# A change to a kernel

A Trainium2 kernel in Tile. Each change is traced through the code before it is run; then its result is given, and at the end why.

## The inputs

From the reference program:

~~~python
kernel_name = 'mk_sandwich_d1_jaxref_r4_75e187'
~~~

The reference program's inputs, by name, type and shape:

~~~text
L0_attn_hidden_states: float32 [8, 512, 1024]
L0_attn_Wq: float32 [1024, 1024]
L0_attn_Wk: float32 [1024, 1024]
L0_attn_Wv: float32 [1024, 1024]
L0_attn_Wo: float32 [1024, 1024]
L0_ffn_weight: float32 [1024, 1024]
L0_ffn_bias: float32 [1024]
L0_ffn_lora_A: float32 [3, 16, 1024]
L0_ffn_lora_B: float32 [3, 1024, 16]
L0_ffn_lora_start_indices: int32 [4]
~~~

## The kernel

This version passes the check below. Parts that the changes do not touch are left out, as marked.

~~~python
from collections import defaultdict
from contextlib import ExitStack
import concourse.bass as bass
import concourse.tile as tile
from concourse import mybir
from concourse.bass import ts
from concourse.masks import make_identity
from concourse._compat import with_exitstack
F32 = mybir.dt.float32
I32 = mybir.dt.int32
AF = mybir.ActivationFunctionType
ALU = mybir.AluOpType
PSUM = bass.MemoryType.PSUM
DRAM = bass.MemoryType.DRAM
P = 128
B, S, E = 8, 512, 1024
HEADS, HD = 16, 64
NT = S // P
NK = E // P
NH = NK // 2
HT = S // 2
NG = 2
HALF = 512
# ... lines 24 to 27 left out
ALL = slice(None)
PRODUCTS = [
    ("L11", "R11", "a"),
    ("S2", "T2", "b"),
    ("S1", "T1", "c"),
    ("S3", "T3", "b"),
    ("L12", "R21", "a"),
    ("L22", "T4", "d"),
    ("S4", "R22", "c"),
]
NP = len(PRODUCTS)
GROUPS = {
    "P1": ("L11", "R11", "A"),
    "P2": ("L12", "R21", "c11"),
    "P3": ("S4", "R22", "A"),
    "P4": ("L22", "T4", "c21"),
    "P5": ("S1", "T1", "c22"),
    "P6": ("S2", "T2", "U"),
    "P7": ("S3", "T3", "c12"),
# ... lines 47 to 49 left out
SUB = 256
SUBS = {
    "P1": ("L11", "R11", "a"),
    "P2": ("L12", "R21", "a"),
    "P3": ("S4", "R22", "c"),
    "P4": ("L22", "T4", "d"),
    "P5": ("S1", "T1", "c"),
    "P6": ("S2", "T2", "b"),
    "P7": ("S3", "T3", "b"),
}
SLOTS = ["P6", "P1", "P3", "P5", "P4", "P7", "P2"]
QK = {"P1": "A", "P2": "B", "P6": "D", "P7": "E", "P4": "F", "P5": "D", "P3": "E"}
ACCS = {"a": 1, "b": 2, "c": 2, "d": 1}
SLOT_L = {"L11": 0, "L12": 1, "S3": 2, "L22": 3, "S1": 4, "S2": 5, "S4": 6}
SLOT_R = {"R11": 0, "R21": 1, "T3": 2, "R22": 3, "T1": 4, "T2": 5, "T4": 6}
# ... lines 65 to 70 left out
class Product:
# ... lines 72 to 84 left out
    def drain(self, n):
# ... lines 86 to 89 left out
        elif n == 2:
            add(self._tmp("u2"), t["p1"], "b")
        elif n == 4:
            add(t["p1"], t["p1"], "b")
            add(self.dest(1, 1), t["p1"], "c")
        elif n == 5:
            nc.scalar.copy(self.dest(0, 0), acc["a"])
        elif n == 6:
            add(self.dest(1, 0), t["p1"], "d")
        elif n == 7:
            add(self.dest(0, 1), t["u2"], "c")
@with_exitstack
def sandwich_kernel(
# ... lines 103 to 105 left out
    wqk: bass.AP,
    wv: bass.AP,
    wo: bass.AP,
    wf: bass.AP,
    lora_a: bass.AP,
    lora_b: bass.AP,
    bias: bass.AP,
    starts: bass.AP,
    rope: bass.AP,
    lora_idx: bass.AP,
    out: bass.AP,
):
    nc = tc.nc
    ctx.enter_context(tc.manual_schedule())
    const = ctx.enter_context(tc.tile_pool(name="const", bufs=1))
    dram = ctx.enter_context(tc.tile_pool(name="dram", bufs=1, space=DRAM))
    ident = const.tile([P, P], F32, name="ident")
    make_identity(nc, ident)
    eps = const.tile([P, 1], F32, name="eps")
    nc.gpsimd.memset(eps, EPS)
    eps_sd = const.tile([P, 1], F32, name="eps_sd")
    attn = [dram.tile([P, NG, 2, 7, 2, P], F32, name=f"attn_{b}") for b in range(B)]
    x1d = [dram.tile([P, NT, E], F32, name=f"x1_{b}") for b in range(B)]
    x1t = [dram.tile([P, NT, NK, P], F32, name=f"x1t_{b}") for b in range(B)]
# ... lines 130 to 136 stand in the diff
        got = []
        for e in evs:
            if isinstance(e, tuple) and e[0] == "pe":
                got.append(e[1]())
        if filler:
            filler()
        got = iter(got)
        for e in evs:
            if not isinstance(e, tuple):
                e()
            elif e[0] == "post":
                e[1](next(got))
    def at(tick, fn, kind=None):
        events[tick].append((kind, fn) if kind else fn)
    def run_rest():
        for k in sorted(events):
            run(k, None)
        assert not events, sorted(events)
    N2 = len(GROUPS) * NP
    env = {}
    LW = {"wv": {}, "wo": {}, "wf": {}}
    RX = {}
# ... lines 159 to 184 stand in the diff
        g, h = int(n[1]) - 1, int(n[2]) - 1
        open_right(pool, q, n)
        if q < B:
            nc.sync.dma_start(out=RX[q, n], in_=attn[q][:, g, h])
            return
        src = x1t[q - B]
        nc.sync.dma_start(
            out=RX[q, n][:, 0:4].rearrange("p (t k) c n -> p t (k c n)", t=2),
            in_=src[:, 2 * h : 2 * h + 2, ts(g, NH), :].rearrange("p t k n -> p t (k n)"),
        )
    def sub_right(q, n, eng):
        t = RX[q, n]
        for out, x, y in SUM_R:
            eng.tensor_tensor(t[:, out], t[:, x], t[:, y], op=ALU.subtract)
    def sum_right(pool, q, n, eng, part=slice(0, 3)):
        x, y = {"T1": ("R12", "R11"), "T2": ("R22", "T1"), "T4": ("R21", "T2"), "T3": ("R22", "R12")}[n]
        if (q, n) in RX:
            pass
        elif n == "T3":
            RX[q, n] = RX[q, "R12"]
        else:
            open_right(pool, q, n)
        for c in (slice(0, 2), slice(2, 4), slice(4, 7))[part]:
            eng.tensor_tensor(RX[q, n][:, c], RX[q, x][:, c], RX[q, y][:, c], op=ALU.subtract)
    def next_roles():
        old = dict(role)
        for new, was in (("R11", "R11"), ("R21", "R21"), ("R12", "T4"), ("R22", "T1"),
                         ("T1", "R12"), ("T2", "T2"), ("T4", "R22")):
# ... lines 213 to 217 left out
    class Group:
        def __init__(self, q, g):
            self.q, self.name = q, f"{q}_{g}"
            self.L, self.R, self.tag = GROUPS[g]
            self.W = LW["wv" if q < 0 else "wo" if q < B else "wf"]
            self.lora = LORA.get(g) if q >= B else None
            self.acc, self.t, self.opened = {}, {}, False
        def product(self, p):
            l, r, a = SUBS[p]
            first = a not in self.acc
            if first:
                self.acc[a] = env["acc"].tile(
                    [P, SUB], F32, tag=a, bufs=ACCS[a], name=f"acc{a}_{self.name}"
                )
            acc = self.acc[a]
            left, right = self.W[self.L], RX[self.q, self.R]
            for k in range(2):
                nc.tensor.matmul(
                    acc, lhsT=right[:, SLOT_R[r], k, :], rhs=left[:, SLOT_L[l], k, :],
                    start=(first and k == 0), stop=True, skip_group_check=True,
                )
            if self.lora and p in LORA_SUB:
                half, cols = self.lora
                i, c = LORA_SUB[p]
                nc.tensor.matmul(
                    acc, lhsT=hts[self.q - B][:, cols[c], :],
                    rhs=env["lb"][:, half * HALF + i * SUB : half * HALF + (i + 1) * SUB],
                    start=False, stop=True, skip_group_check=True,
                )
        def dest(self, i, j):
# ... lines 248 to 250 left out
            return C[self.q, self.tag][:, j, ts(i, SUB)]
        def drain(self, p):
            acc, t = self.acc, self.t
            add = lambda out, x, a: nc.vector.tensor_tensor(out, acc[a], x, op=ALU.add)
            if p == "P1":
                for n, k in (("p1", 1), ("u2", 2)):
                    t[n] = env["tmp"].tile([P, SUB], F32, tag=n, bufs=k, name=f"{n}_{self.name}")
                nc.scalar.copy(t["p1"], acc["a"])
                add(t["u2"], t["p1"], "b")
            elif p == "P7":
# ... lines 261 to 263 left out
            elif p == "P2":
                nc.scalar.copy(self.dest(0, 0), acc["a"])
            elif p == "P3":
                add(self.dest(0, 1), t["u2"], "c")
    def combine(q, out, x, y, eng):
        for j in (ALL,) if eng is nc.vector else (0, 1):
            eng.tensor_tensor(C[q, out][:, j], C[q, x][:, j], C[q, y][:, j], op=ALU.add)
    COMBINE = (
        (18, nc.vector, "c11", "c11", "A"), (38, nc.gpsimd, "c21", "c21", "c12"),
        (45, nc.vector, "U", "U", "A"), (46, nc.vector, "c22", "c22", "U"),
        (47, nc.gpsimd, "c21", "c21", "U"), (48, nc.vector, "c12", "c12", "c22"),
        (52, nc.vector, "c22", "c22", "A"),
    )
    def products(q0, count, order):
        cur, before, todo = None, None, None
        def fill(q, g, p):
            nonlocal cur, before, todo
# ... lines 281 to 287 left out
            if todo:
                todo[0].drain(todo[1])
            todo = (group, name) if group else None
        for n in range(count * N2 + 4):
            q, m = divmod(n, N2)
            g, p = divmod(m, NP)
            run(n, lambda q=q, g=g, p=p: fill(q0 + q, g, p))
    ln = {}
    def stats(key, srcs, step):
        small = env["small"]
        if step == 0:
            ln[key] = small.tile([P, 2, 6], F32, tag="bnst", name=f"bn_{key}")
        if step < 2:
            nc.vector.bn_stats(ln[key][:, step, :], srcs[step])
        if step == 1:
# ... lines 303 to 305 left out
        if step == 2:
# ... lines 307 to 310 left out
        if step == 3:
# ... lines 312 to 317 left out
    def norm(key, dst, src):
        rs, nb = ln[key]
        nc.scalar.activation(dst, src, AF.Identity, bias=nb, scale=rs)
    stay, operands, early, psum = ExitStack(), ExitStack(), ExitStack(), ExitStack()
    right = lambda to, name, bufs=1: to.enter_context(
        tc.tile_pool(name=name, bufs=bufs, side="right")
# ... lines 324 to 327 left out
    gvp, wvp, wvl = (right(operands, name) for name in ("gv", "wv", "wvl"))
    ps_p = env["acc"] = psum.enter_context(tc.tile_pool(name="ps_p0", bufs=1, space=PSUM))
    ps_t = psum.enter_context(tc.tile_pool(name="ps_t0", bufs=2, space=PSUM))
    xp = early.enter_context(tc.tile_pool(name="xp", bufs=4))
    chp = early.enter_context(tc.tile_pool(name="ch0", bufs=1))
    xs = {}
    dve, pool = nc.vector, nc.gpsimd
    def load_x(b, t):
        xs[b, t] = xp.tile([P, E], F32, tag="x", name=f"x_{b}_{t}")
        nc.sync.dma_start(out=xs[b, t], in_=x[b, ts(t, P), :])
    def stats_x(b, t, step):
        stats(f"v{b}_{t}", [xs[b, t][:, ts(h, HALF)] for h in range(2)], step)
    def norm_x(b, t):
        for h in range(2):
            v = xs[b, t][:, ts(h, HALF)]
            norm(f"v{b}_{t}", v, v)
    def transpose_x(b, t, g):
        pt = ps_t.tile([P, NH, P], F32, tag="tp", name=f"ptx_{b}_{t}_{g}")
        for k in range(NH):
            nc.tensor.transpose(pt[:, k, :], xs[b, t][:, ts(NH * g + k, P)], ident)
        return pt
    def keep_x(b, t, g, pt):
        h, c = divmod(t, 2)
# ... lines 351 to 356 left out
    def store_operand(b, n):
        m = SLOT_R[n]
        nc.sync.dma_start(out=xop[b // 2][:, 7 * m : 7 * m + 7, b % 2], in_=RX[b - B, n])
    def store_v(b, tag, half, h):
        nc.sync.dma_start(out=vd[b][:, 2 * h : 2 * h + 2, ts(half, HALF)], in_=C[b - B, tag])
    def plan_x(b, base):
# ... lines 363 to 373 left out
                at(base + k + c, lambda t=t, g=g: transpose_x(b, t, g), "pe")
                at(base + k + c, lambda pt, t=t, g=g: keep_x(b, t, g, pt), "post")
            at(base + k + 3, lambda n=n: sub_right(b - B, n, pool))
        for n, k in (("T1", 38), ("T2", 45), ("T4", 52), ("T3", 63)):
            eng = dve if n in ("T1", "T3") else pool
            for m in range(3):
                at(
                    base + k + (m if eng is dve else 0),
                    lambda n=n, m=m, eng=eng: sum_right(gvp, b - B, n, eng, slice(m, m + 1)),
                )
        for n, k in (
            ("R11", 18), ("R21", 25), ("R22", 40), ("T1", 44), ("T2", 54), ("T4", 60), ("T3", 69)
        ):
            at(base + k, lambda n=n: store_operand(b, n))
    def prepare(t):
        for m in range(4):
            stats_x(0, t, m)
        norm_x(0, t)
    tags = {"L11": "L11", "L12": "L12", "L22": "L22", "L21": "S3"}
    nc.scalar.activation(eps_sd, eps, AF.Sqrt)
    for n in (0, 1, "L11", 2, 3, "L12", "L22", "L21"):
# ... lines 395 to 414 stand in the diff
            at(3 + 2 * g + t - 2, lambda pt, t=t, g=g: keep_x(0, t, g, pt), "post")
    for k, n in ((5, "R12"), (7, "R22")):
        at(k, lambda n=n: sub_right(-B, n, dve))
    for k, n in ((6, "T1"), (8, "T2"), (9, "T4"), (21, "T3")):
        for m in range(3):
# ... lines 420 to 429 stand in the diff
        base = b * N2
        if b + 1 < B:
            plan_x(b + 1, base)
        for k, *op in COMBINE:
# ... lines 434 to 446 stand in the diff
            else:
# ... lines 448 to 465 stand in the diff
    phase_a, streams, work2 = ExitStack(), ExitStack(), {}
    def start_ring():
        early.close()
        work2["ring"] = streams.enter_context(tc.tile_pool(name="ring", bufs=9))
        for n in range(8):
            load_slot(n)
    slots = {}
    def load_slot(n):
        if n >= UQ * N2:
            return
        u, m = divmod(n, N2)
        g, bp = divmod(u, B // 2)
        l, r, _ = GROUPS[list(QK)[m // NP]]
# ... lines 479 to 485 stand in the diff
            slots[n].append(t)
    CU = {}
    def open_cu(u, tag):
        CU[u, tag] = cq.tile([P, 2, 2, 2, 2, P], F32, tag=tag, name=f"{tag}_q{u}")
    def quad_group(u, m):
        n0 = u * N2 + m * NP
        def mm(acc, p, first):
            ls, xs_ = slots.pop(n0 + p)
            for w in range(2):
                for k in range(2):
                    nc.tensor.matmul(
                        acc[:, :, w, :], lhsT=ls[:, k, w, :], rhs=xs_[:, :, k, :],
                        start=(first and w == 0 and k == 0), stop=True, skip_group_check=True,
                    )
        name = list(QK)[m]
        opened = []
        def dest(i, j):
            if not opened:
                opened.append(1)
                open_cu(u, QK[name])
            return CU[u, QK[name]][:, i, j]
        return Product(nc, ps_p, pw, [P, 2, 2, P], f"q{u}_{name}", mm, dest)
    def add_cu(u, out, x, i, eng):
        o, x = CU[u, out][:, i], CU[u, x][:, i]
        eng.tensor_tensor(o, o, x, op=ALU.add)
    qk = {}
    def rotate(u, j, q, step, m={}):
        e, o = (CU[u, n][:, q] for n in (("B", "F"), ("E", "D"))[j])
# ... lines 514 to 518 left out
        if step == 0:
            for i in range(2):
                m[i] = pw.tile([P, 2, 4, P], F32, tag=f"m{i}", name=f"m{i}_{u}_{j}_{q}")
            nc.vector.tensor_tensor(m[0], ov, tab[1], op=ALU.mult)
            nc.vector.tensor_tensor(m[1], ev, tab[1], op=ALU.mult)
        elif step == 1:
            nc.vector.tensor_tensor(ev, ev, tab[0], op=ALU.mult)
            nc.vector.tensor_tensor(ov, ov, tab[0], op=ALU.mult)
        elif step == 2:
            nc.gpsimd.tensor_tensor(ev, ev, m[0], op=ALU.add)
            nc.gpsimd.tensor_tensor(ov, ov, m[1], op=ALU.add)
        else:
            for h in range(4):
                i = 2 * q + h // 2
                if (u, i) not in qk:
                    qk[u, i] = work2["qk"].tile([P, NT, 2, 2, P], F32, tag="qk", name=f"qk_{u}_{i}")
                for c, v in ((0, e), (1, o)):
                    r = (h % 2) * HD + c * 32
                    nc.sync.dma_start(
                        out=qk[u, i][r : r + 32, 2 * j : 2 * j + 2], in_=v[h * 32 : (h + 1) * 32]
                    )
    def plan_unit(u, base):
        dve, pool = nc.vector, nc.gpsimd
        for k, eng, out, x in (
            (15, pool, "B", "A"), (22, pool, "A", "D"), (29, pool, "E", "A"), (36, pool, "F", "E"),
            (43, dve, "A", "D"), (44, dve, "D", "E"), (50, dve, "E", "A"),
        ):
            for i in range(2):
                at(base + k, lambda out=out, x=x, i=i, eng=eng: add_cu(u, out, x, i, eng))
        for j, q, ticks in (
            (0, 0, (39, 40, 41, 43)), (0, 1, (46, 47, 48, 50)),
        ) + (
            ((1, 0, (51, 52, 53, 55)), (1, 1, (54, 55, 56, 58)))
            if u + 1 < UQ else ((1, 0, (50,) * 4), (1, 1, (51,) * 4))
        ):
            for step in range(4):
                at(base + ticks[step], lambda j=j, q=q, step=step: rotate(u, j, q, step))
    ops = {}
    class Pair:
        def __init__(self, u, n):
            self.u = u
            self.i, self.s = divmod(n, 2)
            self.g, bp = divmod(u, B // 2)
            self.b = 2 * bp + self.s
            self.name = f"{u}_{n}"
            self.pr, self.sm, self.ps = {}, {}, {}
        def load(self):
            self.v = work2["v"].tile([P, NT, P], F32, tag="v", name=f"v_{self.name}")
            nc.sync.dma_start(out=self.v, in_=vd[self.b][:, :, ts(NH * self.g + self.i, P)])
        def scores(self, qbs):
            qT, kT = (qk[self.u, self.i][:, :, self.s, w] for w in range(2))
            ps = ps_s.tile([P, 2, S], F32, tag="s", name=f"s_{self.name}_{qbs[0]}")
            at = 0
            for qb in qbs:
                L = (qb + 1) * P
                for j in range(2):
                    r = slice(j * HD, (j + 1) * HD)
                    nc.tensor.matmul(
                        ps[:, j, at : at + L],
# ... lines 578 to 615 left out
        def transpose(self, qbs):
            if qbs[0] == 0:
                self.pT = [
                    work2["work"].tile([P, NT, S], F32, tag="pT", name=f"pT_{self.name}_{j}")
                    for j in range(2)
                ]
            self.pt = []
            for j in range(2):
                pt = ps_t.tile([P, NT, P], F32, tag="tp", name=f"ptp_{self.name}_{qbs[0]}_{j}")
                n = 0
                for qb in qbs:
                    for kb in range(qb + 1):
                        nc.tensor.transpose(pt[:, n, :], self.pr[qb][:, j, ts(kb, P)], ident)
                        n += 1
                self.pt.append(pt)
        def keep(self, qbs):
            for j in range(2):
# ... lines 633 to 636 left out
                else:
                    (qb,) = qbs
                    copy(self.pT[j][:, : qb + 1, ts(qb, P)], self.pt[j][:, : qb + 1, :])
        def values(self):
            self.po = po = ps_v.tile([P, S], F32, tag="v", name=f"po_{self.name}")
            for kb in range(NT):
                for j in range(2):
                    nc.tensor.matmul(
                        po[j * HD : (j + 1) * HD, kb * P :],
                        lhsT=self.v[:, kb, ts(j, HD)],
                        rhs=self.pT[j][:, kb, kb * P :],
                        start=(kb == 0),
                        stop=(kb == NT - 1),
                    )
        def store(self):
            key = self.b, self.g
            if key not in ops:
                ops[key] = work2["ops"].tile([P, 2, 7, 2, P], F32, tag="ops", name=f"ops_{self.b}_{self.g}")
            kq, i = divmod(self.i, 2)
            nc.vector.tensor_copy(
                ops[key][:, :, kq : kq + 3 : 2, i, :],
                self.po[:, :].rearrange("p (h t n) -> p h t n", h=2, t=2),
            )
        def sum(self, step):
            t = ops[self.b, self.g]
            if step < 4:
                out, x, y = SUM_R[step]
                nc.gpsimd.tensor_tensor(t[:, :, out], t[:, :, x], t[:, :, y], op=ALU.subtract)
            else:
                nc.sync.dma_start(out=attn[self.b][:, self.g], in_=t)
        def plan(self, base, last):
            A, B2, C3 = (0, 1), (2,), (3,)
            at(base, lambda: self.scores(A), "pe")
# ... lines 670 to 676 stand in the diff
                at(base + k - 2, lambda qbs=qbs: self.scale(qbs))
                at(base + k, lambda qbs=qbs: self.transpose(qbs), "pe")
                at(base + k, lambda _, qbs=qbs: self.keep(qbs), "post")
            at(base + last, self.values, "pe")
            at(base + last, lambda _: self.store(), "post")
            if self.i == NH - 1:
                for m, k in enumerate((14, 15, 16, 17, 19)):
                    at(base + k, lambda m=m: self.sum(m))
    products(-B, B, lambda q: ORDER)
    psum.close()
    operands.close()
    late = {k - (B * N2 + 4): events[k] for k in sorted(events)}
    events.clear()
    events.update(late)
    cq, pw, trig, chp = (
        streams.enter_context(tc.tile_pool(name=name, bufs=1)) for name in ("cq", "pw", "trig", "ch")
    )
    ps_p = phase_a.enter_context(tc.tile_pool(name="ps_p", bufs=3, space=PSUM))
    ps_s = phase_a.enter_context(tc.tile_pool(name="ps_s", bufs=1, space=PSUM))
    ps_t = phase_a.enter_context(tc.tile_pool(name="ps_t", bufs=2, space=PSUM))
    ps_v = phase_a.enter_context(tc.tile_pool(name="ps_v", bufs=1, space=PSUM))
    cos = trig.tile([P, S], F32, name="cos")
# ... lines 699 to 711 left out
            out=mask[:, S - P :], in_=mask[:, S - P :], compare_op=ALU.is_ge, fill=MASK_VAL,
            base=0, pattern=[[-1, P]], channel_multiplier=1,
        )
        select_adapters(ac)
    def select_adapters(ac):
        nc.sync.dma_start(out=idx_sb, in_=lora_idx)
        st_i = ac.tile([P, 4], I32, name="st_i")
        nc.sync.dma_start(out=st_i, in_=starts.to_broadcast([P, 4]))
        st_f = ac.tile([P, 4], F32, name="st_f")
        nc.vector.tensor_copy(st_f, st_i)
        le = ac.tile([P, 4, B], F32, name="le")
        for n in range(4):
            nc.vector.tensor_scalar(
                le[:, n, :], idx_sb[:, 2:], st_f[:, n : n + 1], None, op0=ALU.is_ge
            )
        low = ac.tile([P, B], F32, name="low")
        nc.vector.tensor_scalar(low, le[:, 0, :], -1.0, 2.0, op0=ALU.mult, op1=ALU.add)
        nc.vector.tensor_tensor(low, low, le[:, 1, :], op=ALU.mult)
        nc.vector.tensor_tensor(low, low, le[:, 0, :], op=ALU.add)
        nc.vector.tensor_scalar(sel, le[:, 3, :], 3.0, None, op0=ALU.add)
        nc.vector.tensor_tensor(sel, sel, low, op=ALU.subtract)
        nc.vector.tensor_tensor(sel, sel, le[:, 2, :], op=ALU.mult)
# ... lines 734 to 742 stand in the diff
        u, m = divmod(n, N2)
        m, p = divmod(m, NP)
        if p == 0:
            before, cur = cur, quad_group(u, m)
        cur.product(p)
        if p:
            cur.drain(p)
        elif before:
            before.drain(NP)
        load_slot(n + 8)
    for u in range(UQ + 1):
# ... lines 754 to 765 stand in the diff
        else:
            run(base, lambda: cur.drain(NP))
            for k in range(base + 1, base + 4):
                run(k, None)
# ... lines 770 to 791 stand in the diff
        wop2 = a.enter_context(tc.tile_pool(name="w2b", bufs=1, side="right"))
        cp = a.enter_context(tc.tile_pool(name="cp", bufs=1, side="right"))
        lc = a.enter_context(tc.tile_pool(name="lc", bufs=1, side="right"))
        rows = a.enter_context(tc.tile_pool(name="rows", bufs=3, side="right"))
        small = a.enter_context(tc.tile_pool(name="small2", bufs=3, side="right"))
        tmp = a.enter_context(tc.tile_pool(name="tmp2", bufs=1, side="right"))
        ps_p = a.enter_context(tc.tile_pool(name="ps_p2", bufs=1, space=PSUM))
        ps_t = a.enter_context(tc.tile_pool(name="ps_t2", bufs=2, space=PSUM))
        env.update(acc=ps_p, cp=cp, tmp=tmp, small=small, cbufs=2)
        la_sb = lc.tile([P, NK, HD], F32, name="la_sb")
        nc.gpsimd.memset(la_sb, 0.0)
        nc.sync.dma_start(out=la_sb[:, :, 0:NR], in_=lora_a.rearrange("(k p) r -> p k r", p=P))
        lb_sb = lc.tile([P, E], F32, name="lb_sb")
        nc.gpsimd.memset(lb_sb, 0.0)
        env["lb"] = lb_sb
        nc.sync.dma_start(out=lb_sb[0:NR, :], in_=lora_b)
        nc.sync.dma_start(out=lb_sb[HD : HD + NR, :], in_=lora_b)
        nc.sync.dma_start(out=lb_sb[NR : NR + 1, :], in_=bias)
        NQ = 2 * B
        hto = {}
        def load_ht(b):
            t = hts[b] = lc.tile([P, 9, P], F32, tag="htb", name=f"htb_{b}")
# ... lines 814 to 818 left out
        def halves(q, t):
            h, j = divmod(t, 2)
# ... lines 821 to 823 left out
        def load_row(q, t):
            row[q, t] = rows.tile([P, E], F32, tag="row", name=f"row_{q}_{t}")
            src = x[q, ts(t, P), :] if q < B else x1d[q - B][:, t, :]
            nc.sync.dma_start(out=row[q, t], in_=src)
        def add_row(q, t, h):
            c = halves(q, t)[h]
            nc.gpsimd.tensor_tensor(c, c, row[q, t][:, ts(h, HALF)], op=ALU.add)
        def store_rows(q, t):
            for h, c in enumerate(halves(q, t)):
                dst = x1d[q][:, t, ts(h, HALF)] if q < B else out[q - B, ts(t, P), ts(h, HALF)]
                nc.sync.dma_start(out=dst, in_=c)
        xT = {}
        def transpose_x1(q, t, g):
# ... lines 837 to 839 left out
            for k in range(NH):
                nc.tensor.transpose(pt[:, k, :], row[q, t][:, ts(NH * g + k, P)], ident)
            return pt
        def keep_x1(q, t, g, pt):
            nc.scalar.copy(xT[q, t // 2][:, t % 2, ts(g, NH), :], pt)
# ... lines 845 to 850 left out
                    start=(k < 2), stop=(k >= NK - 2),
                )
            return ph
        def lora_keep(q, h, ph):
            ht = hto[q, h] = lc.tile([P, 2 * P], F32, tag="ht", name=f"ht_{q}_{h}")
            nc.vector.tensor_scalar(
                ht, ph[:, 0:2, :], sel[:, q : q + 1], idx_sb[:, 1:2], op0=ALU.mult, op1=ALU.add
            )
        def store_x1(q, h):
            nc.sync.dma_start(out=htd[q][:, h * 2 * P : (h + 1) * 2 * P], in_=hto[q, h])
            nc.sync.dma_start(out=x1t[q][:, 2 * h : 2 * h + 2], in_=xT[q, h])
        def plan_right(q, base):
            at(base + 6, next_roles)
            for n, k in (("R11", 10), ("R21", 17), ("R12", 24), ("R22", 31)):
                at(base + k, lambda n=n: load_right(gp, q, n))
                if q >= B:
                    at(base + k + 4, lambda n=n: sub_right(q, n, nc.gpsimd))
            for n, k in (("T1", 38), ("T2", 45), ("T4", 52), ("T3", 63)):
                eng = nc.vector if q >= B and n in ("T1", "T3") else nc.gpsimd
                for m in range(3):
                    at(
                        base + k + (m if eng is nc.vector else 0),
# ... lines 873 to 901 stand in the diff
                key = f"{'o' if q < B else 'y'}{q}_{t}"
                at(k + 2, lambda t=t: load_row(q, t))
                for m in range(4):
                    at(k + m, lambda t=t, m=m, key=key: stats(key, halves(q, t), m))
                for h in range(2):
                    at(k + 4 + h, lambda t=t, h=h, key=key: norm(key, halves(q, t)[h], halves(q, t)[h]))
                    at(k + 6 + h, lambda t=t, h=h: add_row(q, t, h))
                at(k + 12, lambda t=t: store_rows(q, t))
                if q < B:
                    key = f"x{q}_{t}"
                    for m in range(4):
                        at(k + 12 + m, lambda t=t, m=m, key=key: stats(key, halves(q, t), m))
                    for h in range(2):
                        at(k + 16 + h, lambda t=t, h=h, key=key: norm(
                            key, row[q, t][:, ts(h, HALF)], halves(q, t)[h]
                        ))
                    for g in range(2):
                        at(k + 20 + g, lambda t=t, g=g: transpose_x1(q, t, g), "pe")
                        at(k + 20 + g, lambda pt, t=t, g=g: keep_x1(q, t, g, pt), "post")
                    if t % 2:
                        at(k + 23, lambda t=t: lora_in(q, t // 2), "pe")
                        at(k + 23, lambda ph, t=t: lora_keep(q, t // 2, ph), "post")
                        at(k + 26, lambda t=t: store_x1(q, t // 2))
        def plan_last(q, base):
# ... lines 926 to 934 left out
                sd = small.tile([P, 1], F32, tag="sd", name=f"sd_{key}")
                nc.scalar.activation(sd, mv[:, 1:2], AF.Sqrt, bias=eps, scale=1.0)
                ln[key] = mv, sd
            def end(t, h, eng):
                key = f"y{q}_{t}"
                c = halves(q, t)[h]
                norm(key, c, c)
                eng.tensor_tensor(c, c, row[q, t][:, ts(h, HALF)], op=ALU.add)
                nc.sync.dma_start(out=out[q - B, ts(t, P), ts(h, HALF)], in_=c)
            def sum_c12(j):
                nc.vector.tensor_tensor(
                    C[q, "c12"][:, j, :], C[q, "A"][:, j, :], C[q, "U"][:, j, :], op=ALU.add
                )
            dve, pool = nc.vector, nc.gpsimd
            for t in range(3):
                at(base + 34, lambda t=t: load_row(q, t))
            for t in range(2):
                at(base + 46 + t, lambda t=t: [ready(t, 0), ready(t, 1), moments_of(t)])
                at(base + 47 + t, lambda t=t: [stats(f"y{q}_{t}", None, 3), end(t, 0, pool), end(t, 1, pool)])
            at(base + 48, lambda: [load_row(q, 3), ready(2, 1)])
            at(base + 49, lambda: [sum_c12(0), ready(2, 0), moments_of(2), ready(3, 1)])
# ... lines 956 to 968 stand in the diff
                plan_right(q + 1, base)
            if q >= B - 1 and q + 1 < NQ:
                k = 10 if q == B - 1 else 52
                at(base + k, lambda q=q: load_ht(q + 1 - B))
                at(base + k + (6 if q == B - 1 else 1), lambda q=q: sub_ht(q + 1 - B))
            if q == B - 1:
                plan_left(base)
            dve, pool = nc.vector, nc.gpsimd
            for k, e, res, l, r in (
                (18, dve, "c11", "c11", "A"), (38, pool, "c21", "c21", "c12"), (45, dve, "U", "U", "A"),
                (46, dve, "c22", "c22", "U"), (47, pool, "c21", "c21", "U"),
                (48, dve, "c12", "c12", "c22"), (52, dve, "c22", "c22", "A"),
            ) if q + 1 < NQ else (
                (18, dve, "U", "U", "A"), (31, dve, "c12", "c12", "U"), (33, dve, "U", "U", "c22"),
                (34, pool, "c22", "c22", "c12"), (39, pool, "c11", "c11", "A"),
                (45, dve, "c21", "c21", "c12"),
            ):
                at(base + k, lambda a=(q, res, l, r, e): combine(*a))
            if q + 1 < NQ:
                plan_rows(q, base)
            else:
                plan_last(q, base)
        products(0, NQ, lambda q: ORDER if q + 1 < NQ else LAST)
        run_rest()
    gp.release()
    wop.release()
_OUTS = [((B, S, E), "float32")]
def _shape_constants():
    import numpy as np
    inv_freq = np.float32(1.0) / np.power(
        np.float32(10000.0), np.arange(0, HD, 2, dtype=np.float32) / np.float32(HD)
    )
    ang = np.arange(S, dtype=np.float32)[:, None] * inv_freq[None, :]
    rope = np.stack([np.tile(np.cos(ang).T, (4, 1)), np.tile(np.sin(ang).T, (4, 1))])
    idx = np.zeros((P, B + 2), np.float32)
    idx[:, 0] = -1
    for r in (0, HD):
        idx[r : r + NR, 0] = np.arange(NR) // RANK + 2
    idx[NR, 1] = 1
    idx[:, 2:] = np.arange(B)[None, :]
    return rope.astype(np.float32), idx
def kernel(
    L0_attn_hidden_states,
    L0_attn_Wq,
    L0_attn_Wk,
    L0_attn_Wv,
    L0_attn_Wo,
    L0_ffn_weight,
    L0_ffn_bias,
    L0_ffn_lora_A,
    L0_ffn_lora_B,
    L0_ffn_lora_start_indices,
):
    import numpy as np
    import concourse.bacc as bacc
    from concourse.bass_utils import run_bass_kernel_spmd
    def by_octets(w):
        w = np.asarray(w).reshape(2, 2, 2, P, NG, 2, 4, HD // 2, 2)
        w = w.transpose(4, 2, 3, 8, 0, 5, 1, 6, 7).reshape(NG, 2, P, 4, 4, 2, 64)
        return w.transpose(0, 1, 5, 2, 3, 4, 6)
# ... lines 1029 to 1041 stand in the diff
        "starts": np.asarray(L0_ffn_lora_start_indices).reshape(1, 4),
        "rope": rope,
        "lora_idx": idx,
    }
    nc = bacc.Bacc("TRN2", target_bir_lowering=False, num_devices=1, dynamic_dma_scratch_size=1024)
    arrays, args = {}, []
    for name, a in given.items():
        a = np.ascontiguousarray(a)
        arrays[f"in_{name}_dram"] = a
        args.append(
            nc.dram_tensor(
                f"in_{name}_dram", a.shape, mybir.dt.from_np(a.dtype), kind="ExternalInput"
            ).ap()
        )
    for i, (shape, dtype) in enumerate(_OUTS):
        args.append(
            nc.dram_tensor(
                f"out_{i}_dram", shape, mybir.dt.from_np(np.dtype(dtype)), kind="ExternalOutput"
            ).ap()
        )
    with tile.TileContext(nc) as tc:
        sandwich_kernel(tc, *args)
    r = run_bass_kernel_spmd(nc, [arrays], core_ids=[0])
    return r.results[0]["out_0_dram"]
~~~

## The check

Each version is built for the chip and then run in the instruction-level simulator with its race detector on. The run must end, and the outputs must be finite and agree with the reference within bounds. A version can fail by a data race, a semaphore race, a deadlock, NaN or inf, wrong values, a read of memory that it has not written, or a refusal by the build. The simulator fills memory that was never written with NaN and refuses most reads of bytes that still belong to an earlier tile. Tile gives a tile its slot at its first write; tiles of one tag take their slots in the order in which the code first writes them, while other ready work may be reordered; a deadlock over slots is found when the kernel is built.

## Change 1, to the kernel above

~~~diff
--- before.py
+++ after.py
@@ -130,7 +130,8 @@
     htd = [dram.tile([P, S], F32, name=f"ht_{b}") for b in range(B)]
     vd = [dram.tile([P, NT, E], F32, name=f"vd_{b}") for b in range(B)]
     xop = [dram.tile([P, 49, 2, 2, P], F32, name=f"xop_{n}") for n in range(B // 2)]
-    wop_d = [dram.tile([P, 49, 2, 2, P], F32, name=f"wqk_{g}") for g in range(NG)]
+    wqk_d = [dram.tile([P, 49, 2, 2, P], F32, name=f"wqk_{g}") for g in range(NG)]
+    w2_d = {n: dram.tile([P, 49, 2, SUB], F32, name=f"{n}_d") for n in ("wo", "wf")}
     events = defaultdict(list)
     def run(tick, filler):
         evs = events.pop(tick, [])
@@ -159,26 +160,27 @@
     C = {}
     hts = {}
     role = {n: i for i, n in enumerate(("R11", "R21", "R12", "R22", "T1", "T2", "T4"))}
-    def load_left(pool, src, name, n, tag):
+    def load_left(pool, src, n, tag):
         i, j = int(n[1]) - 1, int(n[2]) - 1
-        t = LW[name]["S3" if n == "L21" else n] = pool.tile(
-            [P, 7, 2, SUB], F32, tag=tag, name=f"{name}_{n}"
-        )
+        t = LW["wv"]["S3" if n == "L21" else n] = pool.tile([P, 7, 2, SUB], F32, tag=tag, name=f"wv_{n}")
         nc.sync.dma_start(out=t[:, 0:4], in_=src[i, j])
-    def sub_left(name, n, step, eng):
-        t = LW[name][n]
+    def sub_left(n, step, eng):
+        t = LW["wv"][n]
         out, x, y, op = SUM_L[step]
         eng.tensor_tensor(t[:, out], t[:, x], t[:, y], op=op)
-    def sum_left(pool, name, n, tag, part, eng):
-        W = LW[name]
+    def sum_left(pool, n, part, eng):
+        W = LW["wv"]
         x, y, op = {
             "S1": ("S3", "L22", ALU.add), "S3": ("L11", "S3", ALU.subtract),
             "S2": ("S1", "L11", ALU.subtract), "S4": ("L12", "S2", ALU.subtract),
         }[n]
         if n not in W:
-            W[n] = pool.tile([P, 7, 2, SUB], F32, tag=tag, name=f"{name}_{n}")
+            W[n] = pool.tile([P, 7, 2, SUB], F32, tag=n, name=f"wv_{n}")
         c = slice(2 * part, min(2 * part + 2, 7))
         eng.tensor_tensor(W[n][:, c], W[x][:, c], W[y][:, c], op=op)
+    def load_sums(pool, name, n, tag):
+        t = LW[name][n] = pool.tile([P, 7, 2, SUB], F32, tag=tag, name=f"{name}_{n}")
+        nc.sync.dma_start(out=t, in_=w2_d[name][:, 7 * SLOT_L[n] : 7 * SLOT_L[n] + 7])
     def open_right(pool, q, n):
         RX[q, n] = pool.tile([P, 7, 2, P], F32, tag=f"g{role[n]}", name=f"{n}_{q}")
     def load_right(pool, q, n):
@@ -395,20 +397,20 @@
         if isinstance(n, int):
             load_x(0, n)
         else:
-            load_left(wvp if n == "L21" else wvl, wv, "wv", n, tags[n])
+            load_left(wvp if n == "L21" else wvl, wv, n, tags[n])
     for t in range(2):
         prepare(t)
     for g in range(2):
         for t in range(2):
             keep_x(0, t, g, transpose_x(0, t, g))
     for k in range(4):
-        sub_left("wv", "L11", k, dve)
+        sub_left("L11", k, dve)
     sub_right(-B, "R11", dve)
     at(0, lambda: sub_right(-B, "R21", dve))
     for t in (2, 3):
         at(t - 2, lambda t=t: prepare(t))
     for k in range(4):
-        at(2 + k // 2, lambda k=k: sub_left("wv", "L12", k, dve))
+        at(2 + k // 2, lambda k=k: sub_left("L12", k, dve))
     for g in range(2):
         for t in (2, 3):
             at(3 + 2 * g + t - 2, lambda t=t, g=g: transpose_x(0, t, g), "pe")
@@ -420,10 +422,10 @@
             at(k + m // 2, lambda n=n, m=m: sum_right(gvp, -B, n, dve, slice(m, m + 1)))
     for k, n in ((11, "L22"), (13, "S3")):
         for m in range(4):
-            at(k + m // 2, lambda n=n, m=m: sub_left("wv", n, m, dve))
+            at(k + m // 2, lambda n=n, m=m: sub_left(n, m, dve))
     for k, n, eng in ((16, "S1", dve), (24, "S3", dve), (29, "S2", dve), (34, "S4", pool)):
         for m in range(4):
-            at(k + m, lambda n=n, m=m, eng=eng: sum_left(wvp, "wv", n, n, m, eng))
+            at(k + m, lambda n=n, m=m, eng=eng: sum_left(wvp, n, m, eng))
     for n, k in (("R11", 1), ("R21", 4), ("R22", 9), ("T1", 12), ("T2", 13), ("T4", 16), ("T3", 30)):
         at(k, lambda n=n: store_operand(0, n))
     for b in range(B):
@@ -434,13 +436,13 @@
             at(base + k, lambda b=b, op=op: combine(b - B, *op[1:], op[0]))
         for k, tag, half, h in ((22, "c11", 0, 0), (53, "c21", 1, 0), (54, "c12", 1, 1), (57, "c22", 0, 1)):
             at(base + k, lambda b=b, tag=tag, half=half, h=h: store_v(b, tag, half, h))
-    def plan_wqk(chunks, pool, g, n, ticks):
-        k, w, half = n // 4, n // 2 % 2, n % 2
+    def plan_sums(pool, name, src, dst, ticks):
+        cell = {}
         def load():
-            t = chunks[g, n] = pool.tile([P, 7, 7, 64], F32, tag="chunk", name=f"wc_{g}_{n}")
-            nc.sync.dma_start(out=t[:, 0:4, 0:4], in_=wqk[g, k, w, half])
+            t = cell["t"] = pool.tile([P, 7, 7, 64], F32, tag="chunk", name=f"wc_{name}")
+            nc.sync.dma_start(out=t[:, 0:4, 0:4], in_=src)
         def sums(m):
-            t = chunks[g, n]
+            t = cell["t"]
             out, x, y, op = SUM_L[m % 4]
             if m < 4:
                 out, x, y = (t[:, i, 0:4] for i in (out, x, y))
@@ -448,18 +450,24 @@
                 out, x, y = (t[:, :, i] for i in (out, x, y))
             nc.gpsimd.tensor_tensor(out, x, y, op=op)
         def store():
-            nc.sync.dma_start(
-                out=wop_d[g][:, :, k, w, ts(half, 64)],
-                in_=chunks[g, n][:, :, :, :].rearrange("p r s n -> p (r s) n"),
-            )
+            nc.sync.dma_start(out=dst, in_=cell["t"][:, :, :, :].rearrange("p r s n -> p (r s) n"))
         at(ticks[0], load)
         for m in range(8):
-            at(ticks[1] + m * ticks[2], lambda m=m: sums(m))
-        at(ticks[3], store)
-    chunks = {}
+            at(ticks[1] + m, lambda m=m: sums(m))
+        at(ticks[2], store)
+    def plan_part(pool, name, n, ticks):
+        if name in NG_NAMES:
+            g, (k, w, half) = NG_NAMES[name], (n // 4, n // 2 % 2, n % 2)
+            src, dst = wqk[g, k, w, half], wqk_d[g][:, :, k, w, ts(half, 64)]
+        else:
+            k, c = divmod(n, 4)
+            src = {"wo": wo, "wf": wf}[name][k, c]
+            dst = w2_d[name][:, :, k, ts(c, 64)]
+        plan_sums(pool, f"{name}_{n}", src, dst, ticks)
+    NG_NAMES = {"g0": 0, "g1": 1}
     for n, b in enumerate((1, 2, 3, 3, 4, 5, 6, 7)):
         base = b * N2 + (22 if n == 3 else 0)
-        plan_wqk(chunks, chp, 0, n, (base, base + 4, 1, base + 16))
+        plan_part(chp, "g0", n, (base, base + 4, base + 16))
     at((B - 1) * N2 + 34, lambda: start_ring())
     UQ = NG * B // 2
     PAIRS = B
@@ -479,7 +487,7 @@
         sl, sr, _ = PRODUCTS[m % NP]
         slots[n] = []
         for tag, src, i in (
-            ("ls", wop_d[g], 7 * SLOT_L[l] + SLOT_L[sl]), ("xs", xop[bp], 7 * SLOT_R[r] + SLOT_R[sr])
+            ("ls", wqk_d[g], 7 * SLOT_L[l] + SLOT_L[sl]), ("xs", xop[bp], 7 * SLOT_R[r] + SLOT_R[sr])
         ):
             t = work2["ring"].tile([P, 2, 2, P], F32, tag=tag, name=f"{tag}_{n}")
             nc.sync.dma_start(out=t, in_=src[:, i])
@@ -670,7 +678,7 @@
             at(base, lambda _: self.exps(A), "post")
             at(base + 2, lambda: self.scores(B2), "pe")
             at(base + 2, lambda _: self.exps(B2), "post")
-            at(base + 2, self.load)
+            at(base - 4, self.load)
             at(base + 4, lambda: self.scores(C3), "pe")
             at(base + 4, lambda _: self.exps(C3), "post")
             for k, qbs in ((6, A), (8, B2), (10, C3)):
@@ -734,9 +742,14 @@
         nc.vector.tensor_tensor(sel, sel, low, op=ALU.add)
         nc.vector.tensor_scalar(sel, sel, idx_sb[:, 0:1], None, op0=ALU.is_equal)
     at(10, start_attention)
-    for n in range(8):
-        base = n // 2 * N2 + (2, 20)[n % 2]
-        plan_wqk(chunks, chp, 1, n, (base, base + 4, 1, base + 14))
+    todo = [("g1", n) for n in range(8)], [(w, n) for w in ("wo", "wf") for n in range(8)]
+    for u in range(UQ):
+        starts_at = (2, 20) if u == 0 else (0, 13, 25, 37) if u == 4 else (0, 16, 32)
+        for n, k in enumerate(starts_at):
+            name = todo[0 if u < UQ // 2 and n < 2 else 1].pop(0)
+            base = u * N2 + k
+            plan_part(chp, *name, (base, base + 3, base + 12))
+    assert not todo[0] and not todo[1]
     cur, before = None, None
     def unit_product(n):
         nonlocal cur, before
@@ -754,12 +767,14 @@
         base = u * N2
         if u < UQ:
             plan_unit(u, base)
-        if u:
+        if 0 < u < UQ - 1:
             for n in range(PAIRS):
-                if u == UQ - 1:
-                    Pair(u - 1, n).plan(base + 10 + 5 * n, 11)
-                else:
-                    Pair(u - 1, n).plan(base + 10 + (n * N2 + PAIRS // 2) // PAIRS, 12)
+                Pair(u - 1, n).plan(base + 8 + (n * N2 + PAIRS // 2) // PAIRS, 12)
+        elif u == UQ - 1:
+            for n in range(PAIRS):
+                Pair(u - 1, n).plan(base + 8 + 5 * n, 11)
+            for n in range(PAIRS):
+                Pair(u, n).plan(base + 48 + 6 * n, 12)
         if u < UQ:
             for n in range(base, base + N2):
                 run(n, lambda n=n: unit_product(n))
@@ -770,22 +785,17 @@
             streams.close()
             wop = tc.alloc_tile_pool(name="w2", bufs=1)
             gp = tc.alloc_tile_pool(name="g2", bufs=1)
-            load_left(wop, wo, "wo", "L11", "L11")
+            load_sums(wop, "wo", "L11", "L11")
             load_right(gp, 0, "R11")
-            load_left(wop, wo, "wo", "L12", "L12")
+            load_sums(wop, "wo", "L12", "L12")
             load_right(gp, 0, "R21")
             load_right(gp, 0, "R12")
             load_right(gp, 0, "R22")
-            load_left(wop, wo, "wo", "L22", "L22")
-            load_left(wop, wo, "wo", "L21", "S3")
-            k = base + 6
-            for n in ("L11", "L12", "T1", "T2", "T4", "L22", "S3"):
-                for m in range(3 if n[0] == "T" else 4):
-                    if n[0] == "T":
-                        at(k, lambda n=n, m=m: sum_right(gp, 0, n, nc.gpsimd, slice(m, m + 1)))
-                    else:
-                        at(k, lambda n=n, m=m: sub_left("wo", n, m, nc.gpsimd))
-                    k += 1
+            load_sums(wop, "wo", "L22", "L22")
+            load_sums(wop, "wo", "S1", "S1")
+            for k, n in ((14, "T1"), (18, "T2"), (22, "T4"), (26, "T3")):
+                for m in range(3):
+                    at(base + k + m, lambda n=n, m=m: sum_right(gp, 0, n, nc.gpsimd, slice(m, m + 1)))
             run_rest()
     phase_a.close()
     with ExitStack() as a:
@@ -873,29 +883,9 @@
                         lambda n=n, m=m, eng=eng: sum_right(gp, q, n, eng, slice(m, m + 1)),
                     )
         def plan_left(base):
-            dve = nc.vector
-            for n, tag, k, sums in (
-                ("L11", "L11", 10, (18, 20, 22, 24)), ("L12", "L12", 17, (25, 27, 29, 31)),
-                ("L21", "L22", 24, (32, 34, 36, 38)), ("L22", "S1", 31, (39, 40, 41, 42)),
-            ):
-                pool = wop2 if tag == "S1" else wop
-                at(base + k, lambda n=n, tag=tag, pool=pool: load_left(pool, wf, "wf", n, tag))
-                for m in range(4):
-                    at(
-                        base + sums[m],
-                        lambda n=n, m=m: sub_left("wf", "S3" if n == "L21" else n, m, nc.gpsimd),
-                    )
-            for n, tag, eng, ticks in (
-                ("S1", "S3", dve, (47, 50, 53, 54)), ("S3", None, dve, (59, 60, 66, 67)),
-                ("S2", "S2", nc.gpsimd, (58, 60, 62, 64)), ("S4", "S4", nc.gpsimd, (70, 72, 74, 76)),
-            ):
-                for m in range(4):
-                    at(
-                        base + ticks[m],
-                        lambda n=n, tag=tag, m=m, eng=eng: sum_left(
-                            wop if tag == "S3" else wop2, "wf", n, tag, m, eng
-                        ),
-                    )
+            for n, k in zip(("L11", "L12", "L22", "S1", "S3", "S2", "S4"), range(10, 59, 7)):
+                pool = wop2 if n in ("S2", "S3", "S4") else wop
+                at(base + k, lambda n=n, pool=pool: load_sums(pool, "wf", n, n))
         def plan_rows(q, base):
             for t in range(NT):
                 k = base + 55 + 7 * t
@@ -956,13 +946,8 @@
             at(base + 52, lambda: [sum_c12(1), ready(3, 0), moments_of(3), stats(f"y{q}_2", None, 3),
                                    stats(f"y{q}_3", None, 3)])
             at(base + 53, lambda: [end(2, 0, pool), end(2, 1, dve), end(3, 0, pool), end(3, 1, dve)])
-        for n, k, eng in (
-            ("S1", 15, nc.vector), ("S3", 20, nc.vector), ("S2", 24, nc.gpsimd), ("S4", 33, nc.gpsimd)
-        ):
-            for h in range(4):
-                at(k + h, lambda n=n, h=h, eng=eng: sum_left(wop2, "wo", n, n, h, eng))
-        for h in range(3):
-            at(24 + h, lambda h=h: sum_right(gp, 0, "T3", nc.vector, slice(h, h + 1)))
+        for n in ("S3", "S2", "S4"):
+            load_sums(wop2, "wo", n, n)
         for q in range(NQ):
             base = q * N2
             if q + 1 < NQ:
@@ -1029,13 +1014,16 @@
     def by_quarters(w):
         w = np.asarray(w).reshape(2, 2, 2, P, 2, 2, SUB)
         return w.transpose(4, 0, 3, 5, 1, 2, 6).reshape(2, 2, P, 4, 2, SUB)
+    def by_parts(w):
+        w = w.reshape(2, 2, P, 4, 2, 4, 64).transpose(4, 5, 2, 0, 1, 3, 6)
+        return w.reshape(2, 4, P, 4, 4, 64)
     rope, idx = _shape_constants()
     given = {
         "x": L0_attn_hidden_states,
         "wqk": np.stack([by_octets(L0_attn_Wq), by_octets(L0_attn_Wk)], axis=2),
         "wv": by_quarters(L0_attn_Wv),
-        "wo": by_quarters(L0_attn_Wo),
-        "wf": by_quarters(np.asarray(L0_ffn_weight).T),
+        "wo": by_parts(by_quarters(L0_attn_Wo)),
+        "wf": by_parts(by_quarters(np.asarray(L0_ffn_weight).T)),
         "lora_a": np.asarray(L0_ffn_lora_A).reshape(NR, E).T,
         "lora_b": np.asarray(L0_ffn_lora_B).transpose(0, 2, 1).reshape(NR, E),
         "bias": np.asarray(L0_ffn_bias).reshape(1, E),
~~~

### Trace

1. Hunks in order.
- `wop_d` becomes `wqk_d`; new DRAM `w2_d["wo"]`, `w2_d["wf"]`, each [128, 49, 2, 256].
- `load_left`, `sub_left`, `sum_left` become wv-only; new `load_sums` reads seven rows of `w2_d` into a [P, 7, 2, SUB] tile.
- wv call sites lose the name argument.
- `plan_wqk` becomes `plan_sums` and `plan_part`; same tag "chunk", a private `cell` per chunk.
- Ring loads read `wqk_d`.
- `Pair.plan`: V load moves from base + 2 to base - 4.
- Chunk planning is redone: g1, wo and wf chunks over eight units.
- Pair bases move from +10 to +8; the pairs of the last unit are planned at `base + 48 + 6 * n`.
- wo operands are loaded rather than summed; right sums T1, T2, T4, T3 at +14 to +28.
- `plan_left` and the S3/S2/S4 sums become loads.
- Host: `by_parts` reorders wo and wf.

2. Constants. `N2 = len(GROUPS) * NP` is 7 * 7 = 49. `UQ = NG * B // 2` is 8 and `PAIRS` is 8. Unit 7 has base 343, and the tail u = 8 has base 392.

3. Layout of `by_parts`. Input [2, 2, 128, 4, 2, 256] is reshaped to (i, j, P, 4, k, c, 64); transpose (4, 5, 2, 0, 1, 3, 6) gives (k, c, P, i, j, 4, 64), then [2, 4, 128, 4, 4, 64]. `wo[k, c]` is [128, 4, 4, 64], which matches `t[:, 0:4, 0:4]`. The outer dimension is ij = L11, L12, L21, L22, and `SLOT_L` puts 0, 1, 2 (S3, holding L21 at first), 3, the convention of wqk. The destination `w2_d[name][:, :, k, ts(c, 64)]` is [128, 49, 64], equal to the rearranged chunk. This closes on shapes.

4. Do the chunks cover everything? Units 0 to 3 take two g1 chunks each, so 8. The other list gets 1 in each of units 1, 2, 3, then 4 in unit 4, then 3 in each of 5, 6, 7: 3 + 4 + 9 = 16 = 2 * 8. The assertion `assert not todo[0] and not todo[1]` holds.

5. Is each chunk stored before its successor takes the one buffer? First trip: load 2, sums 5 to 12, store 14; the next load is at 20. In unit 4, loads are at 196, 209, 221, 233 and stores at 208, 221, 233, 245. At tick 221 the store was registered by an earlier `plan_part` than the load, and at 245 likewise, so the list order puts the store first. The last store is 343 + 32 + 12 = 387.

6. Are consumers after these stores? g1's last chunk begins at 147 + 16 = 163 and stores at 175. The first ring load for g = 1 is slot 196, issued from `load_slot(n + 8)` at n = 188. wo and wf are read by `load_sums` after `streams.close()`, past tick 395. Tile tracks those dependencies in traced order, so these reads are covered.

7. V load at `base - 4`. Pair(0, 0) has base 49 + 8 = 57, so its load is at 53, after `start_attention` at 10. The depth of pool "v" is in left-out lines, as is where `work2["v"]` is created. No fault is visible here.

8. The last unit's pairs. `Pair(u, n).plan(base + 48 + 6 * n, 12)` with u = 7, n = 0 gives base 391: V load at 387, `scores(A)` at 391, `scores(B2)` at 393, `scores(C3)` at 395. Are the rotated q and k of unit 7 written by then? In the replaced code, u = 8 gave base 392 + 10 = 402 for that pair.

9. Writers of `qk[7, 0]`. `plan_unit(7, 343)` uses ticks (39, 40, 41, 43) for j = 0, q = 0, so step 3 is at 386. As `u + 1 < UQ` is false, j = 1 uses `(1, 0, (50,) * 4), (1, 1, (51,) * 4)`: ticks 393 and 394. Step 3 stores `qk[u, i][r : r + 32, 2 * j : 2 * j + 2]`, so j = 0 fills token blocks 0 and 1 and j = 1 fills blocks 2 and 3.

10. Readers. `scores((0, 1))` at 391 needs at most L = 256 columns, so blocks 0 and 1, written at 386: that closes. `scores((2,))` has L = 3 * 128 = 384, so it needs token block 2 of `qk[7, 0]`, which only j = 1 writes, at tick 393. The operand lines of the matmul are partly left out, but `L = (qb + 1) * P` is printed, and a 384-column causal score row cannot be formed from blocks 0 and 1.

11. Both fall in tick 393. Which is issued first? `run` begins with `for e in evs: if isinstance(e, tuple) and e[0] == "pe": got.append(e[1]())`, and only later, in its second loop, `if not isinstance(e, tuple): e()`. `scores(B2)` is registered with "pe"; the rotation is plain. So the score is issued ahead of the rotation even though `plan_unit` registered earlier. The tail runs this tick through `for k in range(base + 1, base + 4): run(k, None)` with base 392, so k = 393.

12. Can dependency tracking repair it? Tile derives dependencies from the traced order: the matmul is recorded with no writer of those bytes in this tile, and the later DMA is merely ordered after the read. The tile itself exists from tick 386, so there is no Python KeyError; its slot is held and blocks 2 and 3 are unwritten in its lifetime. The read therefore meets either the NaN fill or bytes last belonging to an earlier "qk" tile.

13. Other pairs. Pair(7, 1) has B2 at 399, after 393. Pair(7, 4), with i = 2, starts at 415, after the q = 1 rotation at 394. Only Pair(7, 0) is early, by one intra-tick order.

14. Remaining places, briefly. wo tags: L11, L12, L22, S1 in `wop` and S3, S2, S4 in `wop2`; `plan_left` uses the same tags in the same pools, so sizes agree. `sum_right` for T1, T2, T4, T3 runs in the order its inputs need: T2 reads T1, T4 reads T2, and T3 overwrites R12 last. The R operands are loaded by `load_right`, whose `attn[0]` rows were stored with units 0 and 4.

15. Weighing. A deadlock over hidden pool depths is possible but nothing printed shows one, and the data layout closes. The one certain fault is at tick 393: `scores(B2)` of Pair(7, 0) reads token block 2 of `qk[7, 0]` before `rotate(7, 1, 0, 3)` writes it. The forecast is a read of memory not written in that tile; NaN downstream would be the second form of the same fault.

Verdict before the run: it reads memory that it has not written, or goes out of bounds (chance of passing: 4 in 100).

### Result

The version read memory that it had not written, or went out of bounds.

~~~text
RuntimeError: Attempt to read data for sbuf tensor qk_7_0_13607 (id: 2510) accessed memory that's potentially conflicting with
  - qk_5_3_10850 (line 542, id: 1979)
~~~

## Trying a fix

Steps 10 and 11 found it: in the message, `qk_7_0` is the tile `scores(B2)` reads at tick 393 before the plain rotation writes blocks 2 and 3. Those bytes still belong to `qk_5_3`, its slot's earlier tile. The read must come one tick later.

~~~diff
--- before.py
+++ after.py
@@ -775,5 +775,5 @@
                 Pair(u - 1, n).plan(base + 8 + 5 * n, 11)
             for n in range(PAIRS):
-                Pair(u, n).plan(base + 48 + 6 * n, 12)
+                Pair(u, n).plan(base + 49 + 6 * n, 12)
         if u < UQ:
             for n in range(base, base + N2):
~~~

`scores(B2)` of Pair(7, 0) moves to tick 394, after the rotation at 393; `scores(A)` at 392 still needs only blocks written at 386. All eight pairs keep their spacing of six. Pair(6, 7) at 386 is now six ticks ahead, the spacing of the other last-unit pairs, with its values at 397. The V load at 388 stays inside the existing cadence. The remaining risk is a later fault, such as weight layout, that the stopped run hid. Chance of passing: 82 in 100.

The patched version passed the check.

The run confirms that a later start removes the refused read; the patched version was not run on a chip. It cures the order. All eight last-unit pairs give up one tick, though Pair(7, 0) alone was early; most of their advance from 402 stays. "The read must come one tick later" is too strong: the j = 1 store could come earlier, with the E sum that feeds it. That the V load fits rests on a left-out pool depth.

## Why change 1 failed

The rule that decides is the kernel's own `run`: within one tick, events of kind "pe" are called first, then the filler, then the plain and "post" events; a "pe" event goes ahead of a plain one whatever the order of registration. A tie between a score and a store therefore always goes to the score. Before the change the first of these pairs began at 392 + 10 = 402, well after both rotations.

A chip would be harmed too (not run): the matmul precedes its data in the traced order and would use another unit's values.

The trace in hindsight. The forecast of the trace was right, and steps 8 to 11 and 13 decided it. Step 12 left open "either the NaN fill or bytes last belonging to an earlier "qk" tile"; the message settles it as the latter. Step 10 rested on the printed `L`, since part of the matmul is left out. Step 7 and the deadlock doubt in step 15 rested on hidden pool depths. The patched version leaves those depths alone, shifts the last unit's V loads by one tick and passes, so no deadlock over them showed.

To carry over. When a consumer is moved to an earlier tick in a tick-scheduled kernel, compare its tick with every producer's, block by block, and where they tie, read in the dispatcher which kind of event is called first.
